# A change to a kernel

A Trainium2 kernel in Tile. Each change is traced through the code before it is run; then its result is given, and at the end why.

## The inputs

From the reference program:

~~~python
kernel_name = 'mk_adj_seq_d2_adj_512_4fa527'
~~~

The reference program's inputs, by name, type and shape:

~~~text
x: float32 [2708, 512]
adj: int32 [2708, 2708]
L0_gnn_Wq: float32 [512, 512]
L0_gnn_bq: float32 [512]
L0_gnn_Wk: float32 [512, 512]
L0_gnn_bk: float32 [512]
L0_gnn_Wv: float32 [512, 512]
L0_gnn_bv: float32 [512]
L0_gnn_Wo: float32 [512, 512]
L0_gnn_bo: float32 [512]
L0_gnn_W1: float32 [2048, 512]
L0_gnn_b1: float32 [2048]
L0_gnn_W2: float32 [512, 2048]
L0_gnn_b2: float32 [512]
L0_gnn_ln1_g: float32 [512]
L0_gnn_ln1_b: float32 [512]
L0_gnn_ln2_g: float32 [512]
L0_gnn_ln2_b: float32 [512]
L1_gnn_Wq: float32 [512, 512]
L1_gnn_bq: float32 [512]
L1_gnn_Wk: float32 [512, 512]
L1_gnn_bk: float32 [512]
L1_gnn_Wv: float32 [512, 512]
L1_gnn_bv: float32 [512]
L1_gnn_Wo: float32 [512, 512]
L1_gnn_bo: float32 [512]
L1_gnn_W1: float32 [2048, 512]
L1_gnn_b1: float32 [2048]
L1_gnn_W2: float32 [512, 2048]
L1_gnn_b2: float32 [512]
L1_gnn_ln1_g: float32 [512]
L1_gnn_ln1_b: float32 [512]
L1_gnn_ln2_g: float32 [512]
L1_gnn_ln2_b: float32 [512]
~~~

## The kernel

This version passes the check below. Parts that the changes do not touch are left out, as marked.

~~~python
from contextlib import ExitStack
import concourse.bass as bass
import concourse.tile as tile
from concourse import mybir
from concourse.masks import make_identity
from concourse._compat import with_exitstack
F32 = mybir.dt.float32
I32 = mybir.dt.int32
U16 = mybir.dt.uint16
BF16 = mybir.dt.bfloat16
AF = mybir.ActivationFunctionType
ALU = mybir.AluOpType
# ... lines 13 to 16 left out
DM = 512
# ... lines 18 to 20 left out
NC = DM // P
NP = NH // 2
NFC = FF // P
# ... lines 24 to 32 left out
CAPS = (22, 14, 13, 12, 12, 11, 11, 10, 10, 9, 9, 9, 9, 8, 8, 8, 7, 7, 7, 6, 5, 3)
SLOTS = 2
# ... lines 35 to 296 left out
        ) as ps_t, tc.tile_pool(name="ps_f", bufs=3, space=PSUM) as ps_f:
# ... lines 298 to 434 left out
def by_edges(ctx: ExitStack, tc: tile.TileContext, x, xT, adj, layers, out, redo):
# ... lines 436 to 439 left out
    NL = len(layers)
    assert len(CAPS) == NT and max(CAPS) < LIST
# ... lines 442 to 451 left out
    wts = ctx.enter_context(tc.tile_pool(name="wts", bufs=1))
    rows = ctx.enter_context(tc.tile_pool(name="rows", bufs=1))
    small = ctx.enter_context(tc.tile_pool(name="small", bufs=4))
    dn = ctx.enter_context(tc.tile_pool(name="dn", bufs=2))
    ps_a = ctx.enter_context(tc.tile_pool(name="ps_a", bufs=1, space=PSUM))
    stage = ctx.enter_context(ExitStack())
    ps_f = ps = ps_s = None
# ... lines 459 to 461 left out
        ps_f = stage.enter_context(tc.tile_pool(name="ps_f", bufs=n, space=PSUM))
# ... lines 463 to 469 left out
    at = None
# ... lines 471 to 485 left out
    flags = const.tile([P, 4 + NL], F32, name="flags")
    nc.vector.memset(flags, 1.0)
    kv_d = [dram.tile([N, 2 * DM], F32, name=f"kv_d{n}") for n in range(NL)]
    q_d = [dram.tile([N, DM], F32, name=f"q_d{n}") for n in range(NL)]
    zT_d = [None] + [dram.tile([NT, P, NC, P], F32, name=f"zT_d{n}") for n in range(1, NL)]
    xb_d = [None] + [dram.tile([N, DM], F32, name=f"xb_d{n}") for n in range(1, NL)]
# ... lines 492 to 495 left out
    def matrix(w, name, tag, by=None):
# ... lines 497 to 505 left out
    def row(w, name, tag=None):
# ... lines 507 to 509 left out
    def given_columns(w, by=nc.sync):
# ... lines 511 to 518 left out
        short = dn.tile([P, DM], F32, tag="row", name="short", bufs=3)
# ... lines 520 to 529 left out
    def row_of(line, name, scale=None):
# ... lines 531 to 554 left out
    def finish(steps):
        for _ in steps:
# ... lines 557 to 567 left out
    def lists_of(pa):
# ... lines 569 to 607 left out
        by = pa.tile([P, LIST], F32, tag="by", name="by", bufs=1)
# ... lines 609 to 723 left out
            at = pa.tile([P, NT], F32, tag="at", name="at", bufs=1)
# ... lines 725 to 786 left out
        def inverted(parts):
# ... lines 788 to 800 left out
            sums = pa.tile([P, 2 * NT], F32, tag="sums", name="sums", bufs=1)
            nc.vector.tensor_copy(sums, to[:, : 2 * NT])
            nc.vector.tensor_tensor(ident_i, sums[:, :NT], sums[:, NT:], ALU.add)
            nc.vector.tensor_scalar(sums[:, :NT], sums[:, :NT], NT, None, ALU.mult)
            nc.vector.tensor_scalar(sums[:, NT:], sums[:, NT:], 1.0 / P, None, ALU.mult)
            nc.vector.tensor_tensor(place_i, sums[:, :NT], sums[:, NT:], ALU.add)
        return lists, counted, (ranked, inverted)
    def first(w, meanwhile):
        xg = []
        def load(by=nc.sync):
# ... lines 811 to 836 left out
        pa = tc.tile_pool(name="pa", bufs=2)
        lists, counted, placing = lists_of(pa.__enter__())
        done, before = 0, None
        for t in range(NT):
# ... lines 841 to 844 left out
            kv = wts.tile([P, 2 * DM], F32, tag=f"w2_{5 + t % 3}", name="kvs")
            k = project(xs, r, wk, "k")
            if t < NT - 1:
                nc.scalar.copy(kv[:r, :DM], k[:r])
            if 0 < t < NT - 1:
                nc.gpsimd.tensor_tensor(kv[:r, :DM], kv[:r, :DM], bk[:r], ALU.add)
# ... lines 851 to 853 left out
            nc.scalar.copy(kv[:r, DM:], v[:r])
            if before:
                nc.scalar.dma_start(**before)
            before = dict(out=kv_d[0][t * P : t * P + r, :], in_=kv[:r])
            if t == 0:
                finish(load())
            while done < min(NT, 1 + LEAD * t):
                lists(done)
                done += 1
                if done == NT:
                    counts = counted()
            if t == 0:
                bk = row_of(short[0], "bk")
                nc.gpsimd.tensor_tensor(kv[:r, :DM], kv[:r, :DM], bk[:r], ALU.add)
# ... lines 868 to 872 left out
        def last_keys():
            nc.vector.tensor_tensor(kv[:r, :DM], k[:r], bk[:r], ALU.add)
            plus_rest(kv[:r, :DM], k, r)
            plus_rest(kv[:r, DM:], v, r)
            nc.scalar.dma_start(**before)
        return bq, wq, parts, placing[1], pa, tokens, last_keys
    def first_queries(bq, wq, parts, inverted, pa, tokens, last_keys, meanwhile):
# ... lines 880 to 896 left out
        for t in range(NT):
# ... lines 898 to 901 left out
            if t == 2:
# ... lines 903 to 905 left out
                at = ctx.enter_context(tc.tile_pool(name="at", bufs=2))
# ... lines 907 to 923 left out
                zTs = [turned_own(g, xr) for g, xr in zip(blocks[0], xrs)]
            if t == OWN + 1:
                for g, zT in zip(blocks[0], zTs):
                    own_query(g, zT, to[g], bq, wq)
                    advance(0.5)
            if t == OWN + 5:
                zTs = [turned_own(order[2], xrs[2])]
            if t == OWN + 6:
                own_query(order[2], zTs[0], to[order[2]], bq, wq)
            meanwhile(t)
        while made:
            written()
        all_made.append(True)
    def list_of(g):
        gather(listed[: size(g), g, :], rec_d, place_i[: size(g), g : g + 1], P * NT)
    def own_rows(g):
        r = size(g)
        xr = dn.tile([P, DM], F32, tag="row", name="xr", bufs=3)
        gather(xr[:r], x, ident_i[:r, g : g + 1])
        return xr
    def turned_own(g, xr):
        zT = dn.tile([P, NC, P], F32, tag="cT", name="zT", bufs=3)
        flip(xr, size(g), zT[:, :, : size(g)])
        return zT
    def own_query(g, zT, to, bq, wq):
        r = size(g)
        q = project(lambda c: zT[:, c, :r], r, wq, "q")
        nc.vector.scalar_tensor_tensor(to[:r], q[:r], DK**-0.5, bq[:r], ALU.mult, ALU.add)
        plus_rest(to[:r], q, r, DK**-0.5)
    def put(table, s, rows, group):
        move = nc.gpsimd.indirect_dma_start(
            out=table[:, :],
            out_offset=bass.IndirectOffsetOnAxis(ap=s, axis=0),
            in_=rows,
            in_offset=None,
            bounds_check=N - 1,
            oob_is_err=False,
        )
        tc.declare_no_dep(move.ins, group=group, reason="no two tokens have one place")
        tc.add_to_no_dep_group(group, move.ins)
        return move
    def checked():
        sc = at.tile([P, LIST, NH], F32, tag="sc", name="checks", bufs=2)
        sc = sc.rearrange("p s h -> p (s h)")
        longer, most, least = sc[:, :NT], sc[:, NT : NT + 1], sc[:, NT + 1 : NT + 3]
        nc.vector.memset(least, 0.0)
        for g in range(NT):
            nc.gpsimd.tensor_copy(longer[:, g : g + 1], minus[:, g, CAPS[g] : CAPS[g] + 1])
        nc.vector.tensor_reduce(most, longer, AX.X, ALU.max)
        nc.vector.tensor_scalar(flags[:, 1:2], most, 0.0, None, ALU.is_lt)
        nc.vector.tensor_reduce(least[:, 0:1], minus[:, : NT - 1, 0], AX.X, ALU.min)
        nc.vector.tensor_copy(least[:LW, 1:2], minus[:LW, NT - 1, 0:1])
        nc.vector.tensor_scalar(flags[:, 2:4], least, 0.0, None, ALU.is_equal)
    def fetch(n, to, table, g):
        r = size(g)
        if n == 0:
            gather(to[:r], table, ident_i[:r, g : g + 1])
        else:
            nc.sync.dma_start(out=to[:r], in_=table[g * P : g * P + r, :])
    def gather(to, table, s, most=N):
        return nc.gpsimd.indirect_dma_start(
            out=to,
            out_offset=None,
            in_=table[:, :],
            in_offset=bass.IndirectOffsetOnAxis(ap=s, axis=0),
            bounds_check=most - 1,
            oob_is_err=False,
        )
    def asked(n, g):
        r = size(g)
        if g in own:
            return own.pop(g)
        if n == 0 and not all_made:
            return None
        q = at.tile([P, DM], F32, tag="q", name="q", bufs=QB)
        fetch(n, q, q_d[n], g)
        return q
    def chunks_of(g):
        S = CAPS[g]
        k = (S + SLOTS - 1) // SLOTS
# ... lines 1004 to 1011 stand in the diff
        def weights(self, kv, s0, c):
            r = self.r
            nc.vector.tensor_tensor(
                kv[:r, :c, :DM],
                kv[:r, :c, :DM],
                self.q[:r].unsqueeze(1).to_broadcast([r, c, DM]),
                ALU.mult,
            )
            nc.vector.tensor_reduce(
                self.sc[:r, s0 : s0 + c, :],
                kv[:r, :c, :DM].rearrange("p s (h d) -> p s h d", d=DK),
                AX.X,
                ALU.add,
            )
        def weigh(self, kv, s0, c):
            r, g, p = self.r, self.g, self.p
            if s0 == 0:
                self.acc = at.tile([P, SLOTS, DM], F32, tag="acc", name="acc", bufs=2)
                self.wide = c
            for s in range(s0, s0 + c):
                nc.scalar.activation(
                    p[:r, s, :], self.sc[:r, s, :], AF.Exp, bias=minus[:r, g, s : s + 1]
                )
            to = self.acc[:r] if s0 == 0 else kv[:r, :, DM:]
            for i in range(1, c):
                for h in range(NH):
                    hd = slice(h * DK, (h + 1) * DK)
                    nc.scalar.activation(
                        to[:, i, hd],
                        kv[:r, i, DM + h * DK : DM + (h + 1) * DK],
                        AF.Copy,
                        scale=p[:r, s0 + i, h : h + 1],
                    )
            nc.vector.tensor_tensor(
                to[:, 0, :].rearrange("p (h d) -> p h d", d=DK),
                kv[:r, 0, DM:].rearrange("p (h d) -> p h d", d=DK),
# ... lines 1048 to 1065 stand in the diff
                AX.X,
                ALU.max,
                apply_absolute_value=True,
            )
            su = small.tile([P, NH], F32, tag="su", name="su")
            nc.vector.tensor_reduce(
                su[:r], self.p[:r, :S, :].rearrange("p s h -> p h s"), AX.X, ALU.add
            )
            nc.vector.reciprocal(su[:r], su[:r])
            self.su = su
        def divided(self):
            r = self.r
            cx = at.tile([P, DM], F32, tag="cx", name="cx", bufs=CXB)
            for h in range(NH):
                hd = slice(h * DK, (h + 1) * DK)
                nc.scalar.activation(
                    cx[:r, hd], self.acc[:r, 0, hd], AF.Copy, scale=self.su[:r, h : h + 1]
                )
            return cx
    places = []
    written = [[] for _ in range(NL)]
    def rows_of_keys(n):
        if n == NL - 1 and not places:
            places.extend([None] * KVB + ["wk", "wv"])
        tag = places[0] if places else None
        if places:
            places.append(places.pop(0))
        if tag is None:
            return at.tile([P, SLOTS, 2 * DM], F32, tag="kv", name="kv", bufs=KVB)
        kv = wts.tile([P, NC, DM], F32, tag=tag, name="kv")
        return kv.rearrange("p c n -> p (c n)").rearrange("p (s n) -> p s n", s=SLOTS)
    def loads(n):
        ready = []
        for g, s0, c in (chunk for g in order for chunk in chunks_of(g)):
            r = size(g)
            kv = rows_of_keys(n)
            for s in range(s0, s0 + c):
                load = gather(kv[:r, s - s0, :], kv_d[n], idx[:r, g, s : s + 1])
                for move in written[n]:
                    tc.add_manual_dep(
                        load.ins,
                        move.ins.name,
                        mybir.DependencyInfo(
                            mybir.DependencyClass.Sync, mybir.DependencyReason.DATA
                        ),
                        reason="every row of keys is in its place",
                    )
                written[n].clear()
            ready.append(kv)
            if len(ready) > EARLY:
                yield ready.pop(0)
        yield from ready
    def norm(z, r, gain, shift, st=None, between=None):
        if st is None:
            st = small.tile([P, 6], F32, tag="st", name="st")
            nc.vector.bn_stats(st[:r], z[:r])
        mv = small.tile([P, 2], F32, tag="mv", name="mv")
        nc.vector.bn_aggr(mv[:r], st[:r])
        va = small.tile([P, 1], F32, tag="va", name="va")
        nc.vector.tensor_scalar(va[:r], mv[:r, 1:2], EPS, None, ALU.add)
        rd = small.tile([P, 1], F32, tag="rd", name="rd")
        nc.gpsimd.tensor_tensor(rd[:r], va[:r], mhalf[:r], ALU.pow)
        nc.vector.scalar_tensor_tensor(
            z[:r], z[:r], mv[:r, 0:1], gain[:r], ALU.subtract, ALU.mult
        )
        if between:
            between()
        nc.vector.scalar_tensor_tensor(z[:r], z[:r], rd[:r], shift[:r], ALU.mult, ALU.add)
    def spread(z):
        st = small.tile([P, 6], F32, tag="st", name="st")
        nc.vector.bn_stats(st, z)
        return st
    def flip(z, r, to, shift=None):
        tp = ps.tile([P, NC, P], F32, tag="g", name="tp")
        for c in range(NC):
            nc.tensor.transpose(tp[:, c, :r], z[:r, c * P : (c + 1) * P], ident[:r, :r])
        if shift is None:
            nc.scalar.copy(to, tp[:, :, :r])
            return
        for c in range(NC):
# ... lines 1146 to 1148 left out
    class Layer:
        def __init__(self, n, w):
            self.n, self.w, self.w1, self.w2, self.due = n, w, [], [], None
            self.apart, self.other = True, False
            self.stores = nc.sync
# ... lines 1154 to 1159 left out
                place = dn.tile([P, DM], F32, tag="row", name="raw", bufs=3)
# ... lines 1161 to 1165 left out
        def load_w1(self, j, by=nc.sync):
# ... lines 1167 to 1171 left out
        def load_w2(self, j, by=nc.sync):
# ... lines 1173 to 1185 left out
        def load_second(self, part, temp):
# ... lines 1187 to 1196 left out
            if self.n == NL - 1:
# ... lines 1198 to 1203 left out
            place = dn.tile([P, DM], F32, tag="row", name="raw", bufs=3)
            self.unsettled += raw_columns(nxt, ("bo",), place)
            self.nbo = self.unsettled[-1][0]
        def preloaded(self, tiles, temp):
            places = []
            for _ in range(2):
                both = at.tile([P, SLOTS, DM], F32, tag="acc", name="zTs", bufs=2)
# ... lines 1211 to 1238 left out
            qs = dn.tile([P, DM], F32, tag="row", name="qs", bufs=3)
# ... lines 1240 to 1254 left out
                xb = dn.tile([P, DM], F32, tag="row", name="xb", bufs=3)
# ... lines 1256 to 1258 left out
        def attended(self, block, got, xbs=None):
            cTs, hs = [], []
            def turn(g):
                r = size(g)
                cx = got.pop(g)
# ... lines 1264 to 1294 left out
        def feed_forward(self, block, hs, hT):
# ... lines 1296 to 1298 left out
            apart = self.n == NL - 1 and block == blocks[-1]
            if apart:
                wide = [
                    at.tile([P, SLOTS, 2 * DM], F32, tag="kv", name="fts", bufs=KVB)
                    for _ in range(2)
                ]
                wide = [t.rearrange("p s (i w) -> p (s i) w", w=2 * P) for t in wide]
# ... lines 1306 to 1335 left out
            for f in range(NFC):
# ... lines 1337 to 1345 left out
                if apart:
                    ft = wide[f // 8][:, f % 8, :]
# ... lines 1348 to 1368 left out
            for g, a, h in zip(block, accs, hs):
# ... lines 1370 to 1385 left out
                if self.n == NL - 1:
# ... lines 1387 to 1389 left out
        def prepared(self):
            place = wts.tile([P, NC, DM], F32, tag="wq", name="forms")
            place = place.rearrange("p c n -> p (c n)")
            W = 2 * P
            self.slots = [place[:, i * W : (i + 1) * W] for i in range(3)]
            sums = place[:, 3 * W : 6 * W].rearrange("p (two s t) -> p two s t", two=2, t=P)
            self.sums = [sums[:, i] for i in range(2)]
# ... lines 1397 to 1399 left out
        def form(self, j):
            w, W = self.w2[j], 2 * P
            b11, b12, b21, b22 = w[:, 0, :W], w[:, 0, W:], w[:, 1, :W], w[:, 1, W:]
            t2, t3, t4 = self.slots if j < NFC // 2 - 2 else self.other_slots
            nc.vector.tensor_tensor(t3, b22, b12, ALU.subtract)
            nc.vector.tensor_tensor(b12, b12, b11, ALU.subtract)
            nc.vector.tensor_tensor(t2, b22, b12, ALU.subtract)
            nc.vector.tensor_tensor(t4, b21, t2, ALU.subtract)
            for i, t in enumerate((t2, t3, t4)):
                nc.sync.dma_start(out=form_d[j, i], in_=t)
        def form_back(self, j):
            W = 2 * P
# ... lines 1412 to 1420 left out
        def feed_forward_by_seven(self, k, block, hs, hT):
            J, W = NFC // 2 - 1, 2 * P
# ... lines 1423 to 1427 left out
            def sums(j):
                f0, f1 = fts[2 * j], fts[2 * j + 1]
                s = self.sums[j % 2]
                nc.vector.tensor_tensor(s[:, 0], f1[:, P:], f0[:, P:], ALU.add)
                nc.vector.tensor_tensor(f0[:, P:], f0[:, :P], f0[:, P:], ALU.subtract)
                nc.vector.tensor_tensor(s[:, 1], s[:, 0], f0[:, :P], ALU.subtract)
                nc.vector.tensor_tensor(s[:, 2], f1[:, :P], s[:, 1], ALU.subtract)
            def products(j):
                f0, f1, w, s = fts[2 * j], fts[2 * j + 1], self.w2[j], self.sums[j % 2]
                t2, t3, t4 = self.slots
                first, last = j == 0, j == J - 1
                for to, left, right, start, stop in (
                    (a1[:, L], f1[:, P:], t4, first, last),
                    (c0[:, R], s[:, 1], t2, first, False),
                    (c1[:, L], f0[:, P:], t3, first, False),
# ... lines 1443 to 1452 left out
            for f in range(NFC):
# ... lines 1454 to 1469 left out
                if f % 2 == 0 and j > 0:
                    sums(j - 1)
# ... lines 1472 to 1475 left out
                f, w = 2 * J + i, self.w2[J]
                nc.tensor.matmul(a0, fts[f][:, :P], w[:, i, :], start=False, stop=False)
            for cols in (L, R):
                for i in range(2):
                    f, w = 2 * J + i, self.w2[J]
                    nc.tensor.matmul(
                        a1[:, cols],
                        fts[f][:, P:],
                        w[:, i, cols],
                        start=False,
                        stop=False,
                    )
            products(J - 1)
            zA, zB = hs
            u2 = dn.tile([P, W], F32, tag="ft", name="u2", bufs=4)
            u34 = dn.tile([P, DM], F32, tag="row", name="u34", bufs=3)
            def twice(t):
                return t.unsqueeze(1).to_broadcast([P, 2, W])
            def pair(t):
                return t.rearrange("p (two n) -> p two n", two=2)
            nc.scalar.copy(u2, c0[:, L])
            nc.vector.tensor_tensor(zA[:, L], u2, zA[:, L], ALU.add)
            nc.vector.tensor_tensor(u2, c0[:, R], u2, ALU.add)
            nc.vector.tensor_tensor(pair(u34), pair(c1), twice(u2), ALU.add)
            nc.vector.tensor_tensor(zB[:, R], c1[:, R], zB[:, R], ALU.add)
            nc.vector.tensor_tensor(zA, a0, zA, ALU.add)
            nc.vector.tensor_tensor(zB, a1, zB, ALU.add)
            nc.vector.tensor_tensor(zA[:, R], u34[:, R], zA[:, R], ALU.add)
            nc.vector.tensor_tensor(pair(zB), pair(zB), twice(u34[:, L]), ALU.add)
            stB = []
            norm(zA, P, self.g2, self.e2, between=lambda: stB.append(spread(zB)))
            norm(zB, P, self.g2, self.e2, stB[0])
            yield list(hs)
        def keys_values(self, block, zs):
            n = self.n + 1
            kvs = at.tile([P, SLOTS, 2 * DM], F32, tag="kv", name="kvs", bufs=KVB)
            zTs = []
            def turn(i):
                g, z = block[i], zs[i]
                r = size(g)
                zT = dn.tile([P, NC, P], F32, tag="cT", name="zT", bufs=3)
                if r < P:
                    nc.gpsimd.memset(zT, 0.0)
                flip(z, r, zT[:, :, :r], self.nbo)
                zTs.append(zT)
            turn(0)
            if block != blocks[-1]:
                turn(1)
            yield
            for i, (g, z) in enumerate(zip(block, zs)):
                r, zT = size(g), zTs[i]
                kv = kvs[:, i, :]
                k = project(lambda c: zT[:, c, :r], r, self.kv[0], "k")
                nc.vector.tensor_tensor(kv[:r, :DM], k[:r], self.bk[:r], ALU.add)
                plus_rest(kv[:r, :DM], k, r)
                if len(zTs) == 1:
                    turn(1)
                v = project(lambda c: zT[:, c, :r], r, self.kv[1], "v")
                nc.scalar.copy(kv[:r, DM:], v[:r])
                plus_rest(kv[:r, DM:], v, r)
                nc.sync.dma_start(out=zT_d[n][g], in_=zT)
                nc.sync.dma_start(out=xb_d[n][g * P : g * P + r, :], in_=z[:r])
                yield
            for i, g in enumerate(block):
                r = size(g)
                written[n].append(
                    put(kv_d[n], ident_i[:r, g : g + 1], kvs[:r, i, :], f"kv{n}")
                )
            yield
    now = Layer(0, layers[0])
    blocks = [(20, 19), (18, 17), (8, 9), (7, 10), (6, 11), (5, 12)]
    blocks += [(4, 13), (3, 14), (2, 15), (1, 16), (NT - 1, 0)]
    NB = len(blocks)
    order = [g for block in blocks for g in block]
    def attend(n, got):
        peak = small.tile([P, NT], F32, tag="peak", name="peak", bufs=1)
        nc.vector.memset(peak, 0.0)
        loaded = loads(n)
        steps = []
        for g in order:
# ... lines 1556 to 1567 stand in the diff
                if i == 0:
                    while q is None:
# ... lines 1570 to 1576 stand in the diff
                if q is None and g != order[-1]:
                    q, later = later or asked(n, order[order.index(g) + 1]), None
                if g == order[-3] and i == 2:
                    later = asked(n, order[-1])
# ... lines 1581 to 1593 stand in the diff
            flags[:, 4 + n : 5 + n], flags[:, 4 + n : 5 + n], SAFE, None, ALU.is_le
        )
    def settled():
        held = small.tile([P, 1], F32, tag="held", name="held", bufs=1)
        nc.vector.tensor_reduce(held, flags, AX.X, ALU.min)
        yield
        pr = ps.tile([P, DM], F32, tag="g", name="pr")
        nc.tensor.matmul(pr[:1, :1], ones[:, :1], held, start=True, stop=True)
        nc.vector.tensor_scalar(redo, pr[:1, :1], P - 0.5, None, ALU.is_lt)
        yield
        yield nc.values_load(redo[0:1, 0:1], min_val=0, max_val=1)
    credit = 0.0
    def advance(more):
        nonlocal credit
        if not more:
            return
        credit = min(credit + more, 1.5)
        while credit > 0 and len(got) < CXB:
            cost = next(ahead, None)
            if cost is None:
                break
            credit -= cost
    def until(g):
        while g not in got:
            next(ahead)
    got = {}
    ahead = attend(0, got)
    early = {}
    def beside_keys(t):
        if t == NT - 3:
            now.load_first()
        if t > NT - 3:
            now.load_second(t + 2 - NT, temp)
    def beside_queries(t):
        if t in (8, 10, 12, 14):
            now.load_w1(t // 2 - 4, nc.gpsimd)
            now.load_w2(t // 2 - 4, nc.gpsimd)
        if t == 6:
            now.settle()
        if t == 16:
            now.load_w1(4, nc.scalar)
            now.load_w2(4, nc.scalar)
        if t > OWN + 1:
            advance(0.65)
        if t == NT - 10:
            early[0] = now.residuals(blocks[0])
        if t == NT - 8:
            until(blocks[0][0])
            early[0] = now.attended(blocks[0], got, early[0])
            next(early[0])
        if t == NT - 7:
            until(blocks[0][1])
            next(early[0])
            for _ in blocks[0]:
                next(early[0])
        if t == NT - 2:
            *_, early[0] = early[0]
            early[0] = early[0], now.turned(blocks[0], early[0])
    def temp():
        return dn.tile([P, DM], F32, tag="h", name="temp", bufs=4)
    first_queries(*first(layers[0], beside_keys), beside_queries)
    behind, pool = None, []
    for n in range(NL):
        last = n == NL - 1
        nxt = None if last else Layer(n + 1, layers[n + 1])
        if n > 0:
            streamed = now.queries(order[10:16])
            got = {}
            ahead = attend(n, got)
            for _ in range(2):
                now.query(*pool.pop(0))
            next(ahead)
            both = now.two(order[8:10])
            pool += [(g, both[:, i]) for i, g in enumerate(order[8:10])]
            next(streamed)
            now.stores = nc.scalar
            while pool:
                if len(pool) < 5:
                    advance(0.65)
                now.query(*pool.pop(0))
            for i, _ in enumerate(streamed):
# ... lines 1675 to 1678 left out
                if len(got) < 2 or i < 3:
                    advance(0.65)
            until(blocks[0][0])
            early[n] = now.attended(blocks[0], got)
# ... lines 1683 to 1703 left out
        for k, block in enumerate(blocks):
# ... lines 1705 to 1718 left out
            for f, zs in enumerate(working):
# ... lines 1720 to 1725 left out
                if more and f == 10 + 2 * (k + n == 0):
                    until(blocks[k + 1][0])
                    projecting = now.attended(blocks[k + 1], got, xbs)
# ... lines 1729 to 1756 left out
                if not last:
                    if (k, f) == (0, 9):
                        now.load_next()
                    if (k, f) == (0, 12):
                        now.kv = [matrix(nxt.w, "Wk", "wk", nc.scalar)]
                    if (k, f) == (0, 13):
                        now.kv.append(matrix(nxt.w, "Wv", "wv", nc.scalar))
# ... lines 1764 to 1842 left out
~~~

## The check

Each version is built for the chip and then run in the instruction-level simulator with its race detector on. The run must end, and the outputs must be finite and agree with the reference within bounds. A version can fail by a data race, a semaphore race, a deadlock, NaN or inf, wrong values, a read of memory that it has not written, or a refusal by the build. The simulator fills memory that was never written with NaN and refuses most reads of bytes that still belong to an earlier tile. Tile gives a tile its slot at its first write; tiles of one tag take their slots in the order in which the code first writes them, while other ready work may be reordered; a deadlock over slots is found when the kernel is built.

## Change 1, to the kernel above

~~~diff
--- before.py
+++ after.py
@@ -1004,8 +1004,9 @@
         cuts = [-(-S * i // k) for i in range(k + 1)]
         return [(g, a, b - a) for a, b in zip(cuts, cuts[1:])]
     class Tile:
-        def __init__(self, g, q):
+        def __init__(self, n, g, q):
             self.g, self.r, self.q = g, size(g), q
+            self.by_dma = n == NL - 1
             self.sc = at.tile([P, LIST, NH], F32, tag="sc", name="sc", bufs=2)
             self.p = at.tile([P, LIST, NH], F32, tag="p", name="p", bufs=2)
             self.acc = None
@@ -1048,18 +1049,26 @@
                 p[:r, s0, :].unsqueeze(2).to_broadcast([r, NH, DK]),
                 ALU.mult,
             )
-            if s0:
+            if s0 and not self.by_dma:
                 nc.vector.tensor_tensor(
                     self.acc[:r, :c, :], self.acc[:r, :c, :], kv[:r, :c, DM:], ALU.add
                 )
-        def sums(self, peak):
-            r, g, S, acc, wide = self.r, self.g, CAPS[self.g], self.acc, self.wide
+        def added(self, kv, s0, c):
+            r = self.r
+            if s0 and self.by_dma:
+                nc.gpsimd.dma_start(
+                    out=self.acc[:r, :c, :], in_=kv[:r, :c, DM:], accum_op=ALU.add
+                )
+        def folded(self):
+            r, acc, wide = self.r, self.acc, self.wide
             while wide > 1:
                 h = wide // 2
                 nc.vector.tensor_tensor(
                     acc[:r, :h, :], acc[:r, :h, :], acc[:r, wide - h : wide, :], ALU.add
                 )
                 wide -= h
+        def sums(self, peak):
+            r, g, S = self.r, self.g, CAPS[self.g]
             nc.vector.tensor_reduce(
                 peak[:r, g : g + 1],
                 self.sc[:r, :S, :].rearrange("p s h -> p (s h)"),
@@ -1556,12 +1565,13 @@
             cuts = chunks_of(g)
             steps += [(g, s0, c, i, i + 1 == len(cuts)) for i, (_, s0, c) in enumerate(cuts)]
             if g == order[1]:
-                steps += [None] * 3
-        steps += [None] * 3
+                steps += [None] * (3 + (n == NL - 1))
+        late = n == NL - 1
+        steps += [None] * (3 + late)
         kv = next(loaded)
         yield 0.0
         q, later = asked(n, order[0]), None
-        done = [None] * 3
+        done = [None] * (3 + late)
         for k, step in enumerate(steps):
             if step:
                 g, s0, c, i, last = step
@@ -1570,7 +1580,7 @@
                         q = asked(n, g)
                         if q is None:
                             yield None
-                    t, q = Tile(g, q), None
+                    t, q = Tile(n, g, q), None
                 if k > 0:
                     kv = next(loaded)
                 t.weights(kv, s0, c)
@@ -1581,13 +1591,22 @@
                 done.append((t, kv, s0, c, last))
             else:
                 done.append(None)
-            t3, t2, t1 = done[-4:-1]
+            t1, t2, t3 = done[-2], done[-3], done[-4]
+            if late and done[-5] and done[-5][-1]:
+                got[done[-5][0].g] = done[-5][0].divided()
+            if late and t2:
+                t2[0].added(*t2[1:4])
             if t1:
                 t1[0].weigh(*t1[1:4])
             if t2 and t2[-1]:
+                if not late:
+                    t2[0].folded()
                 t2[0].sums(peak)
             if t3 and t3[-1]:
-                got[t3[0].g] = t3[0].divided()
+                if late:
+                    t3[0].folded()
+                else:
+                    got[t3[0].g] = t3[0].divided()
             yield c / SLOTS if step else 0.2
         nc.vector.tensor_reduce(flags[:, 4 + n : 5 + n], peak, AX.X, ALU.max)
         nc.vector.tensor_scalar(
~~~

### Trace

1. The hunks in order:
- `Tile.__init__` takes `n` and sets `self.by_dma = n == NL - 1`.
- The vector add in `weigh` is limited to `not self.by_dma`.
- `added` is new: a gpsimd DMA with `accum_op=ALU.add` from `kv[:r, :c, DM:]` into `self.acc[:r, :c, :]`. It touches tags `kv`, `wk`, `wv` and `acc`.
- `folded` takes the halving loop out of `sums`.
- `attend` gets one more `None` after `order[1]`, one at the tail and one in `done`, in the last layer only.
- The constructor call passes `n`.
- The dispatch gains a fourth stage: `added` at two steps' delay, `folded` at three, `divided` at four. No PSUM is touched and no tile is added.

2. Do earlier layers change? With `late` False, `done` starts with three `None`, and after one append it has length 4. `t1, t2, t3 = done[-2], done[-3], done[-4]` gives the same values as the old `t3, t2, t1 = done[-4:-1]`. `late and done[-5]` stops at `late`, so index -5 is not reached with length 4. `t2[0].folded()` followed by `sums(peak)` is the old body in the old order. Those layers are unchanged.

3. Indices in the last layer. `done` starts at length 4 and is 5 after the first append, so `done[-5]` is valid. The tuple is `(t, kv, s0, c, last)`: `[-1]` is `last`, and `t2[1:4]` is `kv, s0, c`, which matches `added(self, kv, s0, c)`. At the last real step L, four `None` steps follow, and at L+4 `done[-5]` is that step's entry. So the last group is divided before the generator reduces `peak`.

4. First trips. Group 20 has `CAPS[20] = 5`, so k = 3, cuts 0, 2, 4, 5, and chunks of 2, 2, 1 at steps 0, 1, 2. Step 1 weighs chunk 0: `acc` gets its slot, `wide = 2`. Step 2 calls `added` on chunk 0, and `if s0` skips it; then chunk 1 is weighed into its own `kv` rows. Step 3 adds chunk 1 by DMA and weighs chunk 2, step 4 adds chunk 2 and runs `sums`, step 5 folds, and step 6 divides. Each chunk is added once, after it is scaled and before the fold. Is c ever above the first chunk's width? Group 21 gives 2, 1; S = 13 gives six 2s and a 1. All are at most 2, so every accumulated slot was written at `s0 == 0`.

5. What does the DMA read? In `weigh`, `to = kv[:r, :, DM:]` for s0 > 0. Index 0 is written by the vector multiply and i ≥ 1 by the scalar activations, each over all heads. `kv[:r, :c, DM:]` is thus fully scaled. `acc` rows beyond r are neither read nor written. No unwritten byte enters.

6. Legality. Source and destination are both F32 in SBUF, so there is no cast. The Trainium skill's DMA page gives accumulate to SWDGE, and `nc.gpsimd.dma_start` is that path. Partitions are in dim 0; each run is 512 fp32 in kv (row step 1024), and acc is contiguous. Even c = 2 as one run is 1024 elements, below the 2048 limit of the accumulate unit. No destination element is named twice. The operand stands.

7. Are successive accumulates into one `acc` ordered? The skill warns that an accumulating DMA beside another access of the same bytes loses data, and that a shared queue gives no order. Chunk 1's DMA at step 3 and chunk 2's at step 4 write overlapping bytes. Neither is put in a no-dependency group (only `put` does that), so Tile records a write-after-write edge and emits a wait on the first one's completion. The same tracking orders the first write at step 1 before the first DMA, and the fold's vector read after the last. Even if the hidden read of the destination were not recorded, the write edge covers it, since all earlier accesses that matter are writes. Closed by `out=self.acc[:r, :c, :]` being an ordinary tracked access.

8. The lifetime of kv grows by one step. At step k, `next(loaded)` emits the gather for chunk k + EARLY; by then `added` has been emitted up to chunk k - 3. The last layer rotates over KVB + 2 places, so the place reused belonged to chunk k + EARLY - KVB - 2, and EARLY ≤ KVB - 1 is needed. KVB and EARLY stand on unprinted lines. In the other layers the ring is KVB, and there weigh has been emitted up to k - 2, so the passing code likely keeps EARLY ≤ KVB - 2. That is stricter, so the two extra places more than cover the extra step. A single-layer kernel would not have that bound, but `d2` in the name and the n > 0 code indicate two layers.

9. The two `acc` buffers. Group A ends at l, group B of kB chunks follows, and the third group C first writes `acc` at l + 2 + kB. A is divided at l + 4. The tightest is B = 21 with `CAPS = 3` and kB = 2: C = 0 weighs at l + 4, in the same iteration. The `divided` call under `done[-5]` stands before `t1[0].weigh`, so A's last reader precedes C's first writer in code order. At the start, 18 follows the four `None` steps: it first weighs at step 11, and 20 is divided at 6. The slot order holds; had `divided` come after `weigh`, it would not.

10. `sc` and `p`, two each: last read in `sums` at l + 2, while C's are written from l + 1 + kB ≥ l + 3. `su` has four buffers, is made at l + 2 and read at l + 4, and at most one other is made in between. No shortage. `cx` is still allocated once per group, in the same order.

11. Does `until` now run ahead onto queries not yet stored? `got[20]` is set at step 6 instead of 5, and step 6 is a `None`, which asks for nothing. The query of 18 is asked at step 3 as before. `got[19]` is set at 9, still before 18 starts at 10. `got[18]` is set at 17, in the last chunk of 17, where 8's query was already asked at tile creation. Later ones run one more chunk ahead. The lines storing the remaining queries (1683 to 1703) are left out, but `order[10:16]` is streamed before the blocks, so the margin is wide.

12. Pool queue order. The accumulate waits for a weigh emitted one step before; a gather ahead of it waits only for chunks already emitted (step 8). No wait points at later work, so no cycle appears. VectorE's two-port modes may delay descriptor writing, which costs time only. Afterwards the `fts` tiles take `kv` slots, after all `added` calls are emitted.

13. Weighing: no fault was found. The riskiest new access is the accumulating DMA on `acc` beside its neighbours; it closes because its `out` is tracked, and the `acc` reuse at group 0 closes because `divided` precedes `weigh`. What remains is the builder's handling of the accumulate and the hidden constants. The forecast is a pass.

Verdict before the run: it passes the check (chance of passing: 80 in 100).

### Result

The version passed the check. It also gave the right result on a Trainium2 chip.

## Why change 1 passed

A near version deadlocked:

~~~text
DeadlockException: Deadlock detected!
Tile xb_13656 (needed by I-13657, InstDMACopy from kernel.py::982) is waiting for a slot of tag 'row' of pool 'dn' (bufs=3); all of that tag's slots are held by xb_13248, xb_13250, xb_13654.
Tile sc_13080 (needed by I-13090, InstTensorReduce from kernel.py::1021) is waiting for a slot of tag 'sc' (without tag= or offset=, a tile's tag is its name) of pool 'at' (bufs=2); all of that tag's slots are held by sc_12834, sc_13026.
Tile pf_13229 (needed by I-13230, InstMatmult from kernel.py::1346) is waiting for a slot of tag 'f' of pool 'ps_f' (bufs=3); all of that tag's slots are held by pf_13147, pf_13181, pf_13220.
[cut]
~~~

From that version to this one:

~~~diff
--- before.py
+++ after.py
@@ -1060,6 +1060,6 @@
                     out=self.acc[:r, :c, :], in_=kv[:r, :c, DM:], accum_op=ALU.add
                 )
-        def sums(self, peak):
-            r, g, S, acc, wide = self.r, self.g, CAPS[self.g], self.acc, self.wide
+        def folded(self):
+            r, acc, wide = self.r, self.acc, self.wide
             while wide > 1:
                 h = wide // 2
@@ -1068,4 +1068,6 @@
                 )
                 wide -= h
+        def sums(self, peak):
+            r, g, S = self.r, self.g, CAPS[self.g]
             nc.vector.tensor_reduce(
                 peak[:r, g : g + 1],
@@ -1590,14 +1592,20 @@
             else:
                 done.append(None)
-            t1 = done[-2]
-            t3, t2 = done[-4 - late], done[-3 - late]
-            if late and done[-3]:
-                done[-3][0].added(*done[-3][1:4])
+            t1, t2, t3 = done[-2], done[-3], done[-4]
+            if late and done[-5] and done[-5][-1]:
+                got[done[-5][0].g] = done[-5][0].divided()
+            if late and t2:
+                t2[0].added(*t2[1:4])
             if t1:
                 t1[0].weigh(*t1[1:4])
             if t2 and t2[-1]:
+                if not late:
+                    t2[0].folded()
                 t2[0].sums(peak)
             if t3 and t3[-1]:
-                got[t3[0].g] = t3[0].divided()
+                if late:
+                    t3[0].folded()
+                else:
+                    got[t3[0].g] = t3[0].divided()
             yield c / SLOTS if step else 0.2
         nc.vector.tensor_reduce(flags[:, 4 + n : 5 + n], peak, AX.X, ALU.max)
~~~

The narrow place is the two-slot tag `sc` at group 21: `CAPS` gives 3, so two chunks. If group 16 ends at step l, group 0 starts at l+3, and `t.weights` writes its `sc` there before that iteration's later stages are emitted. Here `t2 = done[-3]` puts `sums`, the last reader of 16's `sc`, at l+2.

In the near version `sums` still held the fold, which must follow the DMA adds, so `t2 = done[-3 - late]` moved it all to l+3, after the write that needs the slot. The message fits: `sc_13080`, wanted by an `InstTensorReduce`, waits while `sc_12834` and `sc_13026` hold both slots. That these are groups 0, 16 and 21 is likely; the message names no groups. The stuck `xb` and `pf` tiles are likely downstream.

Splitting out `folded` lets `sums` stay at l+2 while the fold goes to l+3.

The near version had a second trap by the code: `divided` at l+4 stood after group 0's `weigh`, the first write of a third `acc` against `bufs=2`. Here `divided` stands before `weigh`. The printed part of the message names no `acc` tile.

The deciding rule, which neither the check's text nor the message states but which the message and the repair bear out: where both stand in one engine's fixed order, a slot's last reader must be emitted before the write that reuses the slot.

The trace in hindsight. Step 10 decided it: `sc` is last read at l+2 and next written no earlier than l+3, exactly the margin the near version lost. Step 9 closes `acc` on the order of `divided` before `t1[0].weigh`, with group 21 rightly picked as tightest. Step 13 names the accumulating DMA as riskiest, while the near version's message points at step 10's slots. 

Step 8 rests on the unprinted `KVB` and `EARLY`, and on two layers inferred from the kernel's name and the `n > 0` code. Step 11 rests on left-out query lines. The pass settles for the build and simulator that no slot or query stalls here and that the accumulates are ordered; the separate chip run gave the right result.

To carry over. When a software pipeline gains a stage, recompute for each rotating tag the step of its last read and of the write that reuses the slot, at the group with fewest chunks, and compare their emission order when both fall in one iteration.
